# A change to a kernel

A Trainium2 kernel in raw Bass. Each change is traced through the code before it is run; then its result is given, and at the end why.

## The inputs

From the reference program:

~~~python
kernel_name = 'mk_adaln_ffn_d1_seqx_r2_d1fd78'
~~~

The reference program's inputs, by name, type and shape:

~~~text
x: float32 [8, 512, 1024]
cond_2048: float32 [8, 1024]
L0_cond_Wq: float32 [512, 512]
L0_cond_Wk: float32 [512, 512]
L0_cond_Wv: float32 [512, 512]
L0_cond_b: float32 [1]
L0_ffn_weight: int8 [1024, 1024]
L0_ffn_w_scale: float32 [1024, 1]
L0_ffn_bias: float32 [1024]
~~~

## The kernel

This version passes the check below.

~~~python
from contextlib import ExitStack
import concourse.bass as bass
from concourse import mybir
ALU = mybir.AluOpType
ACT = mybir.ActivationFunctionType
AX_X = mybir.AxisListType.X
F32 = mybir.dt.float32
F32R = mybir.dt.float32r
BF16 = mybir.dt.bfloat16
F16 = mybir.dt.float16
I8 = mybir.dt.int8
I32 = mybir.dt.int32
P = 128
B, C, T = 8, 512, 1024
H, DH = 16, 32
GH = P // DH
G = H // GH
STEPS = B * G
CT = C // P
TT = T // P
N = 512
QH = T // N
NEG = -1e30
LIFT = 2.0 ** 33
EPS = 1e-07
MAGIC = 1.5 * 2.0 ** 23
ROW_BIAS = 3 * DH
ROW_MAX = ROW_BIAS + 2
ROWS = ROW_MAX + 2
UNITS = QH * TT * GH
MAXES = GH * TT * QH
ROWMAXES = GH * TT // 2
NEGS = 2
BANKS = 3
SUMMED = TT - 2
RING = 8
MAX_SLOT = 12
PRODUCTS = (1, 0, 0, 0,  1, 0, 1, 1,  2, 1, 2, 2,  0, 1, 1, 1,  1, 1, 1, 1,  1, 1, 0, 0,  0, 1, 1, 1,  1, 1, 1, 1,
            1, 1, 1, 1,  1, 1, 1, 1,  1, 1, 2, 1,  1, 2, 1, 2,  1, 2, 1, 2,  1, 1, 1, 1,  1, 1, 1, 1,  1, 1, 1, 1)
assert sum(PRODUCTS) == MAXES
def wait(eng, sem, value):
    if not isinstance(value, int) or value > 0:
        eng.wait_ge(sem, value)
def max_products(s, par, t, main, ahead):
    if t >= MAX_SLOT:
        first = sum(PRODUCTS[MAX_SLOT:t])
        return [(s + 1, 1 - par, first + k) for k in range(PRODUCTS[t])] if ahead else []
    first = MAXES - sum(PRODUCTS[t:MAX_SLOT])
    return [(s, par, first + k) for k in range(PRODUCTS[t])] if main else []
def uses_before(n, per_step, s, each=1):
    if n >= BANKS:
        return each * per_step * s + each * (n - BANKS + 1)
    return each * per_step * (s - 1) + each * (max(k for k in range(per_step) if k % BANKS == n) + 1)
def project(nc, x, mask, wqT, wkT, wvT, qk_d, v_d, bias_d, cond_b, fw, wT, ws_rep, fb_rep, w_scale, f_bias):
    QHI, QLO, KHI, KLO = range(4)
    with ExitStack() as ctx:
        sb = lambda name, shape, dt: ctx.enter_context(nc.sbuf_tensor(name, shape, dt))
        sem = lambda name: ctx.enter_context(nc.semaphore(name))
        w_raw = sb("w_raw", [P, CT, C], F32)
        w_hi = sb("w_hi", [P, 3, CT, C], F32R)
        w_lo = sb("w_lo", [P, 3, CT, C], F32R)
        x_raw = sb("x_raw", [P, CT, T], F32)
        x_hi = sb("x_hi", [P, 2, CT, T], F32R)
        x_lo = sb("x_lo", [P, 2, CT, T], F32R)
        mask_rep = sb("mask_rep", [P, 2, T], F32)
        k_scaled = sb("k_scaled", [P, 2, N], F32)
        part_hi = sb("part_hi", [P, 2, T], F32R)
        part_lo = sb("part_lo", [P, 2, T], F32R)
        v_out = sb("v_out", [P, 2, C], F32)
        m8 = sb("m8", [B, T], F32)
        b8 = sb("b8", [B, 1], F32)
        bias8 = sb("bias8", [B, T], F32)
        bias_hi = sb("bias_hi", [B, T], F32R)
        bias_lo = m8[:, :].bitcast(F32R)
        banks = [ctx.enter_context(nc.psum_tensor(f"proj{i}", [P, N], F32)) for i in range(8)]
        w_loaded = sem("w_loaded")
        w_hi_done = sem("w_hi_done")
        w_lo_done = sem("w_lo_done")
        x_loaded = sem("x_loaded")
        mask_loaded = [sem(f"mask_loaded{i}") for i in range(2)]
        x_hi_done = sem("x_hi_done")
        x_lo_done = sem("x_lo_done")
        proj_done = sem("proj_done")
        q_hi_done = sem("q_hi_done")
        q_lo_done = sem("q_lo_done")
        k_scaled_done = sem("k_scaled_done")
        k_hi_done = sem("k_hi_done")
        k_lo_done = sem("k_lo_done")
        v_done = sem("v_done")
        part_stored = [sem(f"part_stored{i}") for i in range(2)]
        v_stored = [sem(f"v_stored{i}") for i in range(2)]
        small_loaded = sem("small_loaded")
        bias_a = sem("bias_a")
        bias_b = sem("bias_b")
        bias_c = sem("bias_c")
        bias_hi_done = sem("bias_hi_done")
        bias_lo_done = sem("bias_lo_done")
        bias_stored = sem("bias_stored")
        fw_loaded = sem("fw_loaded")
        fw_done = sem("fw_done")
        w8 = w_raw[:, :, :].rearrange("p a b -> p (a b)").bitcast(I8).rearrange("p (a b) -> p a b", a=TT)
        w8_words = w_raw[:, :, :].rearrange("p a b -> p (a b)").bitcast(I32).rearrange("p (a b) -> p a b", a=TT)
        weights = [wqT, wkT, wvT]
        GROUPS = 3 * TT
        STAGES = 2 * CT
        block = ctx.enter_context(nc.Block())
        def each_pair(eng, body):
            for b in range(2):
                body(b, b)
            with eng.Fori(1, B // 2) as pair:
                for par in range(2):
                    body(2 * pair + par, par)
        @block.sync
        def _(sp):
            sp.dma_start(m8[:, :], mask[:, :]).then_inc(small_loaded, 16)
            sp.dma_start(b8[:, :], cond_b.rearrange("(o n) -> o n", o=1).to_broadcast([B, 1])).then_inc(small_loaded, 16)
            for w in range(3):
                wait(sp, w_lo_done, w)
                sp.dma_start(w_raw[:, :, :], weights[w].rearrange("(a p) o -> p a o", p=P)).then_inc(w_loaded, 16)
                if w == 0:
                    sp.dma_start(x_raw[:, :, :], x[0:C, :].rearrange("(a p) t -> p a t", p=P)).then_inc(x_loaded, 16)
                    sp.dma_start(mask_rep[:, 0, :], mask[0:1, :].to_broadcast([P, T])).then_inc(mask_loaded[0], 16)
            sp.wait_ge(w_lo_done, 3)
            sp.dma_start(w8_words, wT.rearrange("(a p) n -> p a n", p=P)).then_inc(fw_loaded, 16)
            sp.dma_start(ws_rep[:, :], w_scale.rearrange("n o -> o n").to_broadcast([P, T])).then_inc(fw_loaded, 16)
            sp.dma_start(fb_rep[:, :], f_bias.rearrange("(o n) -> o n", o=1).to_broadcast([P, T])).then_inc(fw_loaded, 16)
            sp.wait_ge(bias_hi_done, 1)
            sp.wait_ge(bias_lo_done, 1)
            for g in range(G):
                for part, rows in ((0, bias_hi), (1, bias_lo)):
                    sp.dma_start(bias_d[part].rearrange("(b g) t -> g b t", g=G)[g], rows[:, :].bitcast(F32)).then_inc(bias_stored, 16)
            def batch(b, par, last=False):
                if not last:
                    sp.wait_ge(x_lo_done, CT * (b + 1))
                    sp.wait_ge(x_hi_done, CT * (b + 1))
                    sp.dma_start(x_raw[:, :, :], x[bass.ds((b + 1) * C, C), :].rearrange("(a p) t -> p a t", p=P)).then_inc(x_loaded, 16)
                    wait(sp, k_scaled_done, TT * b)
                    sp.dma_start(mask_rep[:, 1 - par, :], mask[bass.ds(b + 1, 1), :].to_broadcast([P, T])).then_inc(mask_loaded[1 - par], 16)
                for e in range(STAGES):
                    kind, g = divmod(e, CT)
                    done_hi, done_lo = ((q_hi_done, q_lo_done), (k_hi_done, k_lo_done))[kind]
                    sp.wait_ge(done_hi, TT * b + 2 * g + 2)
                    sp.wait_ge(done_lo, TT * b + 2 * g + 2)
                    rows = bass.ds((b * G + g) * P, P)
                    sp.dma_start(qk_d[2 * kind][rows, :], part_hi[:, e % 2, :].bitcast(F32)).then_inc(part_stored[e % 2], 16)
                    sp.dma_start(qk_d[2 * kind + 1][rows, :], part_lo[:, e % 2, :].bitcast(F32)).then_inc(part_stored[e % 2], 16)
                for tt in range(TT):
                    sp.wait_ge(v_done, TT * b + tt + 1)
                    sp.dma_start(v_d[bass.ds(b * G, G), :, tt, :].rearrange("g p o -> p g o"),
                                 v_out[:, tt % 2, :].rearrange("p (g o) -> p g o", g=G)).then_inc(v_stored[tt % 2], 16)
            for b in range(2):
                batch(b, b)
            with sp.Fori(1, B // 2 - 1) as pair:
                for par in range(2):
                    batch(2 * pair + par, par)
            batch(B - 2, 0)
            batch(B - 1, 1, last=True)
            sp.wait_ge(bias_stored, 16 * 2 * G)
            for i in range(2):
                sp.wait_ge(part_stored[i], 32 * B * STAGES // 2)
                sp.wait_ge(v_stored[i], 16 * B * TT // 2)
        @block.tensor
        def _(pe):
            def batch(b, par):
                for n in range(GROUPS):
                    kind, i = divmod(n, TT)
                    if isinstance(b, int) and b == 0 and i == 0:
                        pe.wait_ge(w_hi_done, kind + 1)
                        pe.wait_ge(w_lo_done, kind + 1)
                    if n == 0:
                        pe.wait_ge(x_hi_done, CT * (b + 1))
                        pe.wait_ge(x_lo_done, CT * (b + 1))
                    if kind == 0:
                        wait(pe, v_done, TT * (b - 1) + i + 1)
                    elif kind == 1:
                        pe.wait_ge(q_lo_done, TT * b + i + 1)
                    else:
                        pe.wait_ge(k_scaled_done, TT * b + i + 1)
                    terms = [(a, wp, xp) for a in range(CT) for wp, xp in ((w_hi, x_hi), (w_hi, x_lo), (w_lo, x_hi))]
                    for k, (a, wp, xp) in enumerate(terms):
                        if kind < 2:
                            g, th = divmod(i, 2)
                            lhsT = wp[:, kind, a, g * P:(g + 1) * P]
                            rhs = xp[:, par, a, th * N:(th + 1) * N]
                        else:
                            lhsT = xp[:, par, a, i * P:(i + 1) * P]
                            rhs = wp[:, kind, a, :]
                        mm = pe.matmul(banks[i][:, :], lhsT, rhs, start=(k == 0), stop=(k == len(terms) - 1))
                    mm.then_inc(proj_done, 1)
            each_pair(pe, batch)
        @block.scalar
        def _(act):
            def split_x(b, par):
                act.wait_ge(x_loaded, 16 * (b + 1))
                for a in range(CT):
                    if a == 0:
                        wait(act, proj_done, GROUPS * (b - 1))
                    nc.scalar.activation(x_hi[:, par, a, :], x_raw[:, a, :], ACT.Copy).then_inc(x_hi_done, 1)
            for w in range(3):
                act.wait_ge(w_loaded, 16 * (w + 1))
                nc.scalar.activation(w_hi[:, w, :, :], w_raw[:, :, :], ACT.Copy).then_inc(w_hi_done, 1)
                if w == 0:
                    split_x(0, 0)
            act.wait_ge(bias_c, 2)
            nc.scalar.activation(bias_hi[:, :], bias8[:, :], ACT.Copy).then_inc(bias_hi_done, 1)
            def batch(b, par, last=False):
                for n in range(GROUPS):
                    kind, i = divmod(n, TT)
                    g, th = divmod(i, 2)
                    half = slice(th * N, (th + 1) * N)
                    if kind < 2:
                        slot = (kind * CT + g) % 2
                        if th == 0:
                            wait(act, part_stored[slot], 32 * (b * STAGES // 2 + (kind * CT + g) // 2))
                    if kind == 0:
                        act.wait_ge(proj_done, GROUPS * b + n + 1)
                        nc.scalar.activation(part_hi[:, slot, half], banks[i][:, :], ACT.Copy).then_inc(q_hi_done, 1)
                    elif kind == 1:
                        act.wait_ge(k_scaled_done, TT * b + i + 1)
                        nc.scalar.activation(part_hi[:, slot, half], k_scaled[:, i % 2, :], ACT.Copy).then_inc(k_hi_done, 1)
                    else:
                        act.wait_ge(proj_done, GROUPS * b + n + 1)
                        wait(act, v_stored[i % 2], 16 * (b * TT // 2 + i // 2))
                        nc.scalar.activation(v_out[:, i % 2, :], banks[i][:, :], ACT.Copy).then_inc(v_done, 1)
                    if n == TT - 1 and not last:
                        split_x(b + 1, 1 - par)
            for b in range(2):
                batch(b, b)
            with act.Fori(1, B // 2 - 1) as pair:
                for par in range(2):
                    batch(2 * pair + par, par)
            batch(B - 2, 0)
            batch(B - 1, 1, last=True)
        @block.vector
        def _(dve):
            for w in range(3):
                dve.wait_ge(w_hi_done, w + 1)
                nc.vector.tensor_tensor(w_lo[:, w, :, :], w_raw[:, :, :], w_hi[:, w, :, :].bitcast(F32),
                                        ALU.subtract).then_inc(w_lo_done, 1)
                if w == 0:
                    dve.wait_ge(small_loaded, 32)
                    nc.vector.tensor_scalar(bias8[:, :], m8[:, :], -1.0, 1.0, ALU.mult, ALU.add).then_inc(bias_a, 1)
                    dve.wait_ge(bias_a, 1)
                    nc.vector.tensor_scalar(m8[:, :], m8[:, :], b8[:, 0:1], None, ALU.mult).then_inc(bias_b, 1)
                    dve.wait_ge(bias_b, 1)
                    nc.vector.scalar_tensor_tensor(bias8[:, :], bias8[:, :], NEG, m8[:, :],
                                                   ALU.mult, ALU.add).then_inc(bias_c, 1)
                    dve.wait_ge(bias_c, 1)
                    nc.vector.tensor_scalar(bias8[:, :], bias8[:, :], 1.0 / LIFT, None, ALU.mult).then_inc(bias_c, 1)
            dve.wait_ge(bias_hi_done, 1)
            nc.vector.tensor_tensor(bias_lo[:, :], bias8[:, :], bias_hi[:, :].bitcast(F32),
                                    ALU.subtract).then_inc(bias_lo_done, 1)
            dve.wait_ge(fw_loaded, 48)
            nc.vector.tensor_copy(fw[:, :, :], w8).then_inc(fw_done, 1)
            def batch(b, par):
                for i in range(TT):
                    g, th = divmod(i, 2)
                    dve.wait_ge(q_hi_done, TT * b + i + 1)
                    nc.vector.tensor_tensor(part_lo[:, g % 2, th * N:(th + 1) * N], banks[i][:, :],
                                            part_hi[:, g % 2, th * N:(th + 1) * N].bitcast(F32),
                                            ALU.subtract).then_inc(q_lo_done, 1)
                for i in range(TT):
                    th = i % 2
                    if i == 0:
                        dve.wait_ge(mask_loaded[par], 16 * (b // 2 + 1) if isinstance(b, int) else 8 * (b - par) + 16)
                    dve.wait_ge(proj_done, GROUPS * b + TT + i + 1)
                    wait(dve, k_lo_done, TT * b + i - 1)
                    nc.vector.scalar_tensor_tensor(k_scaled[:, i % 2, :], banks[i][:, :], float(DH) ** -0.5,
                                                   mask_rep[:, par, th * N:(th + 1) * N],
                                                   ALU.mult, ALU.mult).then_inc(k_scaled_done, 1)
            each_pair(dve, batch)
        @block.gpsimd
        def _(pool):
            def split_x(b, par):
                for a in range(CT):
                    pool.wait_ge(x_hi_done, CT * b + a + 1)
                    nc.gpsimd.tensor_tensor(x_lo[:, par, a, :], x_raw[:, a, :], x_hi[:, par, a, :].bitcast(F32),
                                            ALU.subtract).then_inc(x_lo_done, 1)
            split_x(0, 0)
            def batch(b, par, last=False):
                if not last:
                    split_x(b + 1, 1 - par)
                for i in range(TT):
                    g, th = divmod(i, 2)
                    pool.wait_ge(k_hi_done, TT * b + i + 1)
                    nc.gpsimd.tensor_tensor(part_lo[:, g % 2, th * N:(th + 1) * N], k_scaled[:, i % 2, :],
                                            part_hi[:, g % 2, th * N:(th + 1) * N].bitcast(F32),
                                            ALU.subtract).then_inc(k_lo_done, 1)
            for b in range(2):
                batch(b, b)
            with pool.Fori(1, B // 2 - 1) as pair:
                for par in range(2):
                    batch(2 * pair + par, par)
            batch(B - 2, 0)
            batch(B - 1, 1, last=True)
def attend(nc, x, qk_d, v_d, bias_d, recip_d, fw, ws_rep, fb_rep, out):
    with ExitStack() as ctx:
        sb = lambda name, shape, dt: ctx.enter_context(nc.sbuf_tensor(name, shape, dt))
        psum = lambda name: ctx.enter_context(nc.psum_tensor(name, [P, N], F32))
        sem = lambda name: ctx.enter_context(nc.semaphore(name))
        q_stack = [sb(f"q_stack{i}", [P, QH, GH, N], F32R) for i in range(2)]
        k_stack = [sb(f"k_stack{i}", [P, GH, T], F32R) for i in range(2)]
        v_in = sb("v_in", [P, 2, TT, P], F32)
        probs = sb("probs", [P, RING, GH, N], F32)
        acc = sb("acc", [P, QH, GH, N], F32)
        y_raw = sb("y_raw", [P, 2, N], F32)
        sums = sb("sums", [P, 2, N], F32)
        recips = sb("recips", [P, 2, GH * N // P], F32)
        y = sb("y", [P, T], F32)
        q_int = sb("q_int", [P, T], BF16)
        qT = sb("qT", [P, TT, P], BF16)
        absmax = sb("absmax", [P, 1], F32)
        scale = sb("scale", [P, 1], F32)
        inv_scale = sb("inv_scale", [P, 1], F32)
        prod = sb("prod", [P, 2, N], F32)
        half16 = sb("half16", [P, 2, N], F16)
        res = sb("res", [P, T], F32)
        neg_half = sb("neg_half", [P, 2, ROWMAXES, QH], F32)
        neg_max = sb("neg_max", [P, 2, ROWMAXES], F32)
        max_hi = sb("max_hi", [ROWMAXES, 2, P], F32R)
        max_lo = sb("max_lo", [ROWMAXES, 2, P], F32R)
        ident = sb("ident", [P, P], F32)
        ident16 = sb("ident16", [P, P], BF16)
        ones = sb("ones", [P, DH], F32)
        magic = sb("magic", [P, 2], F32)
        score = [psum(f"score{i}") for i in range(BANKS)]
        rowmax = [psum(f"rowmax{i}") for i in range(BANKS)]
        pv = psum("pv")
        misc = psum("misc")
        misc16 = misc[:, :].bitcast(BF16)
        const_set = sem("const_set")
        zeroed = sem("zeroed")
        k_loaded = [sem(f"k_loaded{i}") for i in range(2)]
        q1_loaded = [sem(f"q1_loaded{i}") for i in range(2)]
        q2_loaded = [sem(f"q2_loaded{i}") for i in range(2)]
        v_loaded = [sem(f"v_loaded{i}") for i in range(2)]
        res_loaded = sem("res_loaded")
        max_rows = [sem(f"max_rows{i}") for i in range(2)]
        out_stored = sem("out_stored")
        score_done = sem("score_done")
        rowmax_done = sem("rowmax_done")
        pv_done = sem("pv_done")
        maxT_done = sem("maxT_done")
        sum_done = sem("sum_done")
        qT_done = sem("qT_done")
        ffn_done = sem("ffn_done")
        exp_done = sem("exp_done")
        max_hi_done = sem("max_hi_done")
        y_raw_done = sem("y_raw_done")
        sums_out = sem("sums_out")
        qT_out = sem("qT_out")
        neg_half_done = sem("neg_half_done")
        neg_max_done = sem("neg_max_done")
        max_lo_done = sem("max_lo_done")
        sums_gathered = sem("sums_gathered")
        recip_done = sem("recip_done")
        recip_stored = sem("recip_stored")
        recip_spread = sem("recip_spread")
        y_done = sem("y_done")
        absmax_done = sem("absmax_done")
        scale_done = sem("scale_done")
        inv_done = sem("inv_done")
        rounded = sem("rounded")
        q_done = sem("q_done")
        prod_done = sem("prod_done")
        acc_done = sem("acc_done")
        pair_done = sem("pair_done")
        half_done = sem("half_done")
        res_done = sem("res_done")
        ADDS = SUMMED - 1
        LOADS_K = 16 * 5
        LOADS_Q = 16 * 3
        MAX_ROWS = 16 * 2
        block = ctx.enter_context(nc.Block())
        def all_steps(eng, body):
            body(-1, 1, main=False, prev=False)
            body(0, 0, prev=False)
            body(1, 1)
            body(2, 0)
            with eng.Fori(1, STEPS // 2 - 1) as pair:
                body(2 * pair + 1, 1)
                body(2 * pair + 2, 0)
            body(STEPS - 1, 1, ahead=False)
            body(STEPS, 0, main=False, ahead=False)
        def uses(s, par):
            return (s - par) // 2 + 1
        @block.sync
        def _(sp):
            def load_q(s, par, half, loaded):
                rows = lambda part: qk_d[part][bass.ds(s * P, P), half * N:(half + 1) * N].rearrange("(h r) t -> r h t", h=GH)
                for k, part in enumerate((0, 0, 1)):
                    sp.dma_start(q_stack[par][k * DH:(k + 1) * DH, half, :, :].bitcast(F32), rows(part)).then_inc(loaded[par], 16)
            def load_k(s, par):
                rows = lambda part: qk_d[part][bass.ds(s * P, P), :].rearrange("(h r) t -> r h t", h=GH)
                for k, part in enumerate((2, 3, 2)):
                    sp.dma_start(k_stack[par][k * DH:(k + 1) * DH, :, :].bitcast(F32), rows(part)).then_inc(k_loaded[par], 16)
                for part in range(2):
                    row = bias_d[part][bass.ds(s, 1), :].rearrange("o (h t) -> o h t", h=1).to_broadcast([1, GH, T])
                    sp.dma_start(k_stack[par][ROW_BIAS + part:ROW_BIAS + part + 1, :, :].bitcast(F32), row).then_inc(k_loaded[par], 16)
            def store_max(par, chunk):
                for part, rows in ((0, max_hi), (1, max_lo)):
                    dst = q_stack[par][ROW_MAX + part:ROW_MAX + part + 1, chunk, :, :]
                    sp.dma_start(dst.bitcast(F32), rows[:, chunk, :].bitcast(F32)).then_inc(max_rows[chunk], 16)
            def gather_sums(s, half):
                sp.wait_ge(sums_out, 2 * s + half + 1)
                sp.dma_start(recips[:, half, :], sums[0:P:DH, half, :]).then_inc(sums_gathered, 16)
            def spread_recips(s, half):
                sp.wait_ge(recip_done, 2 * s + half + 1)
                sp.dma_start(recip_d[half].rearrange("h (j c) -> (h j) c", j=DH), recips[:, half, :]).then_inc(recip_stored, 16)
                sp.wait_ge(recip_stored, 16 * (2 * s + half + 1))
                sp.dma_start(sums[:, half, :], recip_d[half].rearrange("h (o q) -> h o q", o=1).to_broadcast([GH, DH, N])).then_inc(recip_spread, 16)
            sp.wait_ge(const_set, 9)
            load_q(0, 0, 0, q1_loaded)
            load_k(0, 0)
            load_q(0, 0, 1, q2_loaded)
            sp.dma_start(v_in[:, 0, :, :], v_d[0]).then_inc(v_loaded[0], 16)
            load_q(1, 1, 0, q1_loaded)
            def step(s, par, prev=True, main=True, ahead=True):
                if main and ahead:
                    wait(sp, score_done, UNITS * s)
                    load_k(s + 1, 1 - par)
                    load_q(s + 1, 1 - par, 1, q2_loaded)
                    wait(sp, pv_done, QH * TT * s)
                    sp.dma_start(v_in[:, 1 - par, :, :], v_d[bass.ds(s + 1, 1)].rearrange("o p a c -> (o p) a c")).then_inc(v_loaded[1 - par], 16)
                if prev:
                    wait(sp, out_stored, 32 * (s - 1))
                    sp.dma_start(res[:, :], x[bass.ds((s - 1) * P, P), :]).then_inc(res_loaded, 16)
                if prev:
                    gather_sums(s - 1, 1)
                    spread_recips(s - 1, 1)
                if main:
                    sp.wait_ge(max_hi_done, 2 * s + 2)
                    sp.wait_ge(max_lo_done, 2 * s + 2)
                    store_max(par, 1)
                if main and not (isinstance(s, int) and s + 2 >= STEPS):
                    sp.wait_ge(score_done, UNITS * s + UNITS // 2)
                    load_q(s + 2, par, 0, q1_loaded)
                if prev:
                    for half in range(2):
                        sp.wait_ge(res_done, 2 * (s - 1) + half + 1)
                        sp.dma_start(out[bass.ds((s - 1) * P, P), half * N:(half + 1) * N],
                                     res[:, half * N:(half + 1) * N]).then_inc(out_stored, 16)
                if main:
                    gather_sums(s, 0)
                if ahead:
                    sp.wait_ge(max_hi_done, 2 * s + 3)
                    sp.wait_ge(max_lo_done, 2 * s + 3)
                    store_max(1 - par, 0)
                if main:
                    spread_recips(s, 0)
            step(-1, 1, main=False, prev=False)
            step(0, 0, prev=False)
            step(1, 1)
            step(2, 0)
            with sp.Fori(1, STEPS // 2 - 2) as pair:
                step(2 * pair + 1, 1)
                step(2 * pair + 2, 0)
            step(STEPS - 3, 1)
            step(STEPS - 2, 0)
            step(STEPS - 1, 1, ahead=False)
            step(STEPS, 0, main=False, ahead=False)
            sp.wait_ge(out_stored, 32 * STEPS)
        @block.tensor
        def _(pe):
            def scores(s, par, t):
                half, kt, h = t // (TT * GH), t // GH % TT, t % GH
                if t % (UNITS // 2) == 0:
                    pe.wait_ge(max_rows[half], MAX_ROWS * (s + 1))
                wait(pe, exp_done, uses_before(t, UNITS, s))
                pe.matmul(score[t % BANKS][:, :], k_stack[par][0:ROWS, h, kt * P:(kt + 1) * P],
                          q_stack[par][0:ROWS, half, h, :], start=True, stop=True).then_inc(score_done, 1)
            def row_max(s, par, m):
                i, half = divmod(m, 2)
                chunk, h, qt = i // ROWMAXES, i // GH % GH, i % GH
                if m == 0:
                    pe.wait_ge(k_loaded[par], LOADS_K * uses(s, par))
                    pe.wait_ge(q1_loaded[par], LOADS_Q * uses(s, par))
                if m == MAXES // 2:
                    pe.wait_ge(q2_loaded[par], LOADS_Q * uses(s, par))
                wait(pe, neg_half_done, uses_before(m, MAXES, s, NEGS))
                pe.matmul(rowmax[m % BANKS][:, :], q_stack[par][0:ROW_MAX, chunk, h, qt * P:(qt + 1) * P],
                               k_stack[par][0:ROW_MAX, h, half * N:(half + 1) * N], start=True, stop=True).then_inc(rowmax_done, 1)
            def weigh(s, par, kt):
                half = kt // TT
                pe.wait_ge(exp_done, UNITS * s + GH * (kt + 1))
                if kt == 0:
                    pe.wait_ge(v_loaded[par], 16 * uses(s, par))
                if kt % TT == 0:
                    wait(pe, y_raw_done, 2 * s + half)
                for h in range(GH):
                    mm = pe.matmul(pv[h * DH:(h + 1) * DH, :], v_in[:, par, kt % TT, h * DH:(h + 1) * DH],
                                   probs[:, kt % RING, h, :], start=(kt % TT == 0), stop=(kt % TT == TT - 1))
                mm.then_inc(pv_done, 1)
            def sum_rows(s, half, k):
                if k == 0:
                    term = probs[:, SUMMED, :, :]
                    pe.wait_ge(pair_done, GH * (2 * s + half + 1))
                else:
                    term = acc[:, half, :, :]
                    pe.wait_ge(acc_done, ADDS * (2 * s + half + 1))
                for h in range(GH):
                    mm = pe.matmul(misc[h * DH:(h + 1) * DH, :], ones[:, :], term[:, h, :], start=(k == 0), stop=(k == 1))
                if k == 1:
                    mm.then_inc(sum_done, 1)
            def turn_max(s, chunk):
                pe.wait_ge(neg_max_done, 2 * s + chunk + 1)
                pe.transpose(misc[0:ROWMAXES, 0:P], neg_max[:, chunk, :], ident[:, :]).then_inc(maxT_done, 1)
            def ffn(half, part):
                for tt in range(part * TT // 2, (part + 1) * TT // 2):
                    mm = pe.matmul(misc[:, :], qT[:, tt, :], fw[:, tt, half * N:(half + 1) * N],
                                   start=(tt == 0), stop=(tt == TT - 1))
                if part == 1:
                    mm.then_inc(ffn_done, 1)
            SUMS_0, SUMS_1 = (49, 51), (8, 10)
            def step(s, par, prev=True, main=True, ahead=True):
                for t in range(UNITS):
                    if main:
                        scores(s, par, t)
                    products = max_products(s, par, t, main, ahead)
                    for product in products[:1]:
                        row_max(*product)
                    if t == 3 and prev:
                        weigh(s - 1, 1 - par, QH * TT - 1)
                    if t % GH == GH - 1 and t > GH and main:
                        weigh(s, par, t // GH - 1)
                    if t == SUMS_1[0] and prev:
                        if main:
                            pe.wait_ge(max_lo_done, 2 * s + 1)
                        else:
                            pe.wait_ge(sums_out, 2 * s - 1)
                    if t in SUMS_1 and prev:
                        sum_rows(s - 1, 1, SUMS_1.index(t))
                    if t == 16 and main:
                        if prev:
                            pe.wait_ge(sums_out, 2 * s)
                        else:
                            pe.wait_ge(max_lo_done, 1)
                        turn_max(s, 1)
                    if t == 35 and prev:
                        pe.wait_ge(q_done, 2 * s)
                        if main:
                            pe.wait_ge(max_lo_done, 2 * s + 2)
                        else:
                            pe.wait_ge(sums_out, 2 * s)
                        for tt in range(TT):
                            tr = pe.transpose(misc16[:, tt * P:(tt + 1) * P], q_int[:, tt * P:(tt + 1) * P], ident16[:, :])
                        tr.then_inc(qT_done, 1)
                    if t == 40 and prev:
                        pe.wait_ge(qT_out, 2 * s)
                    if t in (40, 42) and prev:
                        ffn(0, (t - 40) // 2)
                    if t == 45 and prev:
                        pe.wait_ge(prod_done, 2 * s - 1)
                    if t in (45, 47) and prev:
                        ffn(1, (t - 45) // 2)
                    if t == SUMS_0[0] and main:
                        if prev:
                            pe.wait_ge(prod_done, 2 * s)
                        else:
                            pe.wait_ge(max_lo_done, 2 * s + 2)
                    if t in SUMS_0 and main:
                        sum_rows(s, 0, SUMS_0.index(t))
                    if t == 54 and ahead:
                        wait(pe, sums_out, 2 * s + 1)
                        turn_max(s + 1, 0)
                    for product in products[1:]:
                        row_max(*product)
            pe.wait_ge(const_set, 9)
            all_steps(pe, step)
        @block.scalar
        def _(act):
            def exps(s, t):
                half, kt, h = t // (TT * GH), t // GH % TT, t % GH
                if h == 0:
                    wait(act, pv_done, QH * TT * s + t // GH - RING + 1)
                    before = 2 * s + half
                    if kt < SUMMED:
                        wait(act, acc_done, ADDS * (before - 1) + max(kt, 1))
                    elif kt == SUMMED:
                        wait(act, sum_done, before)
                    else:
                        wait(act, pair_done, GH * before)
                act.wait_ge(score_done, UNITS * s + t + 1)
                nc.scalar.activation(probs[:, kt, h, :], score[t % BANKS][:, :], ACT.Exp).then_inc(exp_done, 1)
            def high_max(s, chunk):
                act.wait_ge(maxT_done, 2 * s + chunk + 1)
                wait(act, max_rows[chunk], MAX_ROWS * s)
                nc.scalar.activation(max_hi[:, chunk, :], misc[0:ROWMAXES, 0:P], ACT.Copy).then_inc(max_hi_done, 1)
            def take_y(s, half):
                act.wait_ge(pv_done, QH * TT * s + (half + 1) * TT)
                wait(act, y_done, 2 * (s - 1) + half + 1)
                nc.scalar.activation(y_raw[:, half, :], pv[:, :], ACT.Copy).then_inc(y_raw_done, 1)
            def take_sums(s, half):
                act.wait_ge(sum_done, 2 * s + half + 1)
                nc.scalar.activation(sums[:, half, :], misc[:, :], ACT.Copy).then_inc(sums_out, 1)
            def round_rows(s, half):
                cols = slice(half * N, (half + 1) * N)
                act.wait_ge(inv_done, s + 1)
                nc.scalar.activation(y[:, cols], y[:, cols], ACT.Identity, bias=magic[:, 0:1], scale=inv_scale[:, 0:1]).then_inc(rounded, 1)
            def make_ints(s, half):
                cols = slice(half * N, (half + 1) * N)
                act.wait_ge(rounded, 2 * s + half + 1)
                wait(act, qT_done, s)
                nc.scalar.activation(q_int[:, cols], y[:, cols], ACT.Identity, bias=magic[:, 1:2]).then_inc(q_done, 1)
            def take_qT(s, half):
                toks = slice(half * TT // 2, (half + 1) * TT // 2)
                act.wait_ge(qT_done, s + 1)
                wait(act, ffn_done, 2 * s)
                nc.scalar.activation(qT[:, toks, :], misc16[:, half * N:(half + 1) * N], ACT.Copy).then_inc(qT_out, 1)
            def step(s, par, prev=True, main=True, ahead=True):
                for t in range(UNITS):
                    if main:
                        exps(s, t)
                    if t == 4 and prev:
                        take_y(s - 1, 1)
                    if t == 11 and prev:
                        take_sums(s - 1, 1)
                    if t == 17 and main:
                        high_max(s, 1)
                    if t in (27, 29) and prev:
                        round_rows(s - 1, (t - 27) // 2)
                    if t in (31, 33) and prev:
                        make_ints(s - 1, (t - 31) // 2)
                    if t == 36 and main:
                        take_y(s, 0)
                    if t in (37, 38) and prev:
                        take_qT(s - 1, t - 37)
                    if t == 52 and main:
                        take_sums(s, 0)
                    if t == 55 and ahead:
                        high_max(s + 1, 0)
            act.wait_ge(const_set, 9)
            all_steps(act, step)
        @block.vector
        def _(dve):
            for stack in q_stack:
                nc.vector.memset(stack[ROW_BIAS:P, :, :, :].bitcast(F32), LIFT).then_inc(const_set, 1)
            for stack in k_stack:
                nc.vector.memset(stack[ROW_BIAS:P, :, :].bitcast(F32), 1.0).then_inc(const_set, 1)
            nc.vector.memset(ones[:, :], 1.0).then_inc(const_set, 1)
            nc.vector.memset(magic[:, 0:1], MAGIC).then_inc(const_set, 1)
            nc.vector.memset(magic[:, 1:2], -MAGIC).then_inc(const_set, 1)
            def reduce(s, m):
                chunk, i, half = m // (MAXES // 2), m // QH % ROWMAXES, m % QH
                dve.wait_ge(rowmax_done, MAXES * s + m + 1)
                nc.vector.tensor_reduce(neg_half[:, chunk, i, half:half + 1], rowmax[m % BANKS][:, :],
                                        AX_X, ALU.max, negate=True).then_inc(neg_half_done, NEGS)
            def join_halves(s, chunk):
                dve.wait_ge(neg_half_done, NEGS * MAXES * s + NEGS * (chunk + 1) * MAXES // 2)
                nc.vector.tensor_tensor(neg_max[:, chunk, :], neg_half[:, chunk, :, 0], neg_half[:, chunk, :, 1],
                                        ALU.min).then_inc(neg_max_done, 1)
            def low_max(s, chunk):
                dve.wait_ge(max_hi_done, 2 * s + chunk + 1)
                nc.vector.tensor_tensor(max_lo[:, chunk, :], misc[0:ROWMAXES, 0:P],
                                        max_hi[:, chunk, :].bitcast(F32), ALU.subtract).then_inc(max_lo_done, 1)
            def recip(s, half):
                dve.wait_ge(sums_gathered, 16 * (2 * s + half + 1))
                nc.vector.reciprocal(recips[:, half, :], recips[:, half, :]).then_inc(recip_done, 1)
            def add_pair(s, half, h):
                if h == 0:
                    dve.wait_ge(exp_done, UNITS * s + (half + 1) * UNITS // 2)
                    dve.wait_ge(pv_done, QH * TT * s + half * TT + SUMMED + 1)
                nc.vector.tensor_tensor(probs[:, SUMMED, h, :], probs[:, SUMMED, h, :], probs[:, SUMMED + 1, h, :],
                                        ALU.add).then_inc(pair_done, 1)
            def normalise(s, half):
                dve.wait_ge(recip_spread, 16 * (2 * s + half + 1))
                dve.wait_ge(y_raw_done, 2 * s + half + 1)
                if half == 0:
                    wait(dve, q_done, 2 * s)
                nc.vector.tensor_tensor(y[:, half * N:(half + 1) * N], y_raw[:, half, :], sums[:, half, :],
                                        ALU.mult).then_inc(y_done, 1)
            def scales(s):
                dve.wait_ge(y_done, 2 * s + 2)
                nc.vector.tensor_reduce(absmax[:, :], y[:, :], AX_X, ALU.max, apply_absolute_value=True).then_inc(absmax_done, 1)
                dve.wait_ge(absmax_done, s + 1)
                wait(dve, prod_done, 2 * s)
                nc.vector.tensor_scalar(scale[:, :], absmax[:, :], EPS, 1.0 / 127.0, ALU.max, ALU.mult).then_inc(scale_done, 1)
                dve.wait_ge(scale_done, s + 1)
                nc.vector.reciprocal(inv_scale[:, :], scale[:, :]).then_inc(inv_done, 1)
            def scale_product(s, half):
                dve.wait_ge(ffn_done, 2 * s + half + 1)
                wait(dve, half_done, 2 * (s - 1) + half + 1)
                nc.vector.scalar_tensor_tensor(prod[:, half, :], misc[:, :], scale[:, 0:1],
                                               ws_rep[:, half * N:(half + 1) * N], ALU.mult, ALU.mult).then_inc(prod_done, 1)
            PAIRS_0 = (36, 38, 40, 42)
            def step(s, par, prev=True, main=True, ahead=True):
                for t in range(UNITS):
                    if t in range(2, 2 + GH) and prev:
                        add_pair(s - 1, 1, t - 2)
                    if t == 18 and main:
                        low_max(s, 1)
                    if t == 14 and prev:
                        recip(s - 1, 1)
                    if t == 22 and prev:
                        normalise(s - 1, 1)
                    if t == 23 and prev:
                        scales(s - 1)
                    if t in PAIRS_0 and main:
                        add_pair(s, 0, PAIRS_0.index(t))
                    if t == 43 and prev:
                        scale_product(s - 1, 0)
                    if t == 48 and prev:
                        scale_product(s - 1, 1)
                    if t == 56 and ahead:
                        low_max(s + 1, 0)
                    if t == 58 and main:
                        recip(s, 0)
                    if t == 12 and prev:
                        normalise(s - 1, 0)
                    for own, _, m in max_products(s, par, t, main, ahead):
                        reduce(own, m)
                        if m % (MAXES // 2) == MAXES // 2 - 1:
                            join_halves(own, m // (MAXES // 2))
            all_steps(dve, step)
        @block.gpsimd
        def _(pool):
            for eye in (ident, ident16):
                nc.gpsimd.memset(eye[:, :], 0.0).then_inc(zeroed, 1)
            for k, eye in enumerate((ident, ident16)):
                pool.wait_ge(zeroed, 2)
                nc.gpsimd.affine_select(out=eye[:, :], in_=eye[:, :], compare_op=ALU.not_equal, fill=1.0, base=0,
                                        pattern=[[-1, P]], channel_multiplier=1).then_inc(const_set, 1)
            def add(s, half, k):
                unit = half * TT + k
                pool.wait_ge(exp_done, UNITS * s + GH * (unit + 1))
                if k == 1:
                    wait(pool, sum_done, 2 * (s - 1) + half + 1)
                    first = probs[:, 0, :, :]
                else:
                    pool.wait_ge(acc_done, ADDS * (2 * s + half) + k - 1)
                    first = acc[:, half, :, :]
                nc.gpsimd.tensor_tensor(acc[:, half, :, :], first, probs[:, k, :, :], ALU.add).then_inc(acc_done, 1)
            def finish(s, half):
                cols = slice(half * N, (half + 1) * N)
                pool.wait_ge(prod_done, 2 * s + half + 1)
                nc.gpsimd.tensor_tensor(half16[:, half, :], prod[:, half, :], fb_rep[:, cols], ALU.add).then_inc(half_done, 1)
                pool.wait_ge(half_done, 2 * s + half + 1)
                pool.wait_ge(res_loaded, 16 * (s + 1))
                nc.gpsimd.tensor_tensor(res[:, cols], res[:, cols], half16[:, half, :], ALU.add).then_inc(res_done, 1)
            def step(s, par, prev=True, main=True, ahead=True):
                if main:
                    for k in range(1, SUMMED):
                        add(s, 0, k)
                    add(s, 1, 1)
                if prev:
                    for half in range(2):
                        finish(s - 1, half)
                if main:
                    for k in range(2, SUMMED):
                        add(s, 1, k)
            all_steps(pool, step)
def program(nc, x, mask, wqT, wkT, wvT, cond_b, wT, w_scale, f_bias, out):
    x = x.rearrange("b c t -> (b c) t")
    out = out.rearrange("b c t -> (b c) t")
    qk_d = [nc.dram_tensor(f"qk_part{i}", [B * C, T], F32, kind="Internal").ap() for i in range(4)]
    v_d = nc.dram_tensor("v_steps", [STEPS, P, TT, P], F32, kind="Internal").ap()
    bias_d = [nc.dram_tensor(f"bias_part{i}", [STEPS, T], F32, kind="Internal").ap() for i in range(2)]
    recip_d = nc.dram_tensor("recips_by_head", [QH, GH, N], F32, kind="Internal").ap()
    with ExitStack() as ctx:
        fw = ctx.enter_context(nc.sbuf_tensor("fw", [P, TT, T], BF16))
        ws_rep = ctx.enter_context(nc.sbuf_tensor("ws_rep", [P, T], F32))
        fb_rep = ctx.enter_context(nc.sbuf_tensor("fb_rep", [P, T], F32))
        project(nc, x, mask, wqT, wkT, wvT, qk_d, v_d, bias_d, cond_b, fw, wT, ws_rep, fb_rep, w_scale, f_bias)
        attend(nc, x, qk_d, v_d, bias_d, recip_d, fw, ws_rep, fb_rep, out)
def kernel(x, cond_2048, L0_cond_Wq, L0_cond_Wk, L0_cond_Wv, L0_cond_b, L0_ffn_weight, L0_ffn_w_scale, L0_ffn_bias):
    import numpy as np
    import concourse.bacc as bacc
    from concourse.bass_utils import run_bass_kernel_spmd
    nc = bacc.Bacc("TRN2", target_bir_lowering=False, num_devices=1)
    laid_out = {
        "x": x, "mask": cond_2048,
        "wqT": np.asarray(L0_cond_Wq).T, "wkT": np.asarray(L0_cond_Wk).T, "wvT": np.asarray(L0_cond_Wv).T,
        "cond_b": L0_cond_b, "wT": np.ascontiguousarray(np.asarray(L0_ffn_weight).T).view(np.int32),
        "w_scale": L0_ffn_w_scale, "f_bias": L0_ffn_bias,
    }
    arrays, aps = {}, []
    for name, a in laid_out.items():
        a = np.ascontiguousarray(a)
        arrays[name] = a
        aps.append(nc.dram_tensor(name, a.shape, mybir.dt.from_np(a.dtype), kind="ExternalInput").ap())
    aps.append(nc.dram_tensor("out", (B, C, T), F32, kind="ExternalOutput").ap())
    program(nc, *aps)
    r = run_bass_kernel_spmd(nc, [arrays], core_ids=[0])
    return r.results[0]["out"]
~~~

## The check

Each version is built for the chip and then run in the instruction-level simulator with its race detector on. The run must end, and the outputs must be finite and agree with the reference within bounds. A version can fail by a data race, a semaphore race, a deadlock, NaN or inf, wrong values, a read of memory that it has not written, or a refusal by the build. The simulator fills memory that was never written with NaN and refuses most reads of bytes that still belong to an earlier tile. The race detector takes semaphore waits and drains, with what follows from them, as order. Queue order serves between TensorE's matmuls and transposes, except in the row-tile case below; on another engine it does not order a compute instruction's write after an earlier compute instruction's read, whatever the distance. It also counts as data races, when nothing orders them, two engines on one PSUM bank and 32-partition quadrant, reads included; two matmuls from different row tiles of one tiling mode into one bank and quadrant; and two Pool instructions in which different Q7 cores both read or both write the same 16 partitions, the cores being counted from each operand's start partition. A wait on an engine's compute instruction covers its earlier compute instructions. Most reads of SBUF or PSUM bytes last written under another tensor's name are refused, padding included.

## Change 1, to the kernel above

~~~diff
--- before.py
+++ after.py
@@ -35,8 +35,8 @@
 SUMMED = TT - 2
 RING = 8
 MAX_SLOT = 12
-PRODUCTS = (1, 0, 0, 0,  1, 0, 1, 1,  2, 1, 2, 2,  0, 1, 1, 1,  1, 1, 1, 1,  1, 1, 0, 0,  0, 1, 1, 1,  1, 1, 1, 1,
-            1, 1, 1, 1,  1, 1, 1, 1,  1, 1, 2, 1,  1, 2, 1, 2,  1, 2, 1, 2,  1, 1, 1, 1,  1, 1, 1, 1,  1, 1, 1, 1)
+PRODUCTS = (1, 1, 0, 1,  0, 1, 0, 1,  2, 1, 2, 2,  1, 1, 1, 1,  1, 0, 1, 1,  1, 1, 0, 0,  0, 1, 1, 1,  1, 1, 1, 1,
+            1, 1, 1, 1,  1, 1, 1, 1,  1, 1, 2, 1,  1, 2, 1, 2,  1, 1, 2, 1,  1, 1, 1, 1,  1, 1, 1, 1,  1, 1, 1, 1)
 assert sum(PRODUCTS) == MAXES
 def wait(eng, sem, value):
     if not isinstance(value, int) or value > 0:
@@ -493,11 +493,11 @@
                 mm.then_inc(pv_done, 1)
             def sum_rows(s, half, k):
                 if k == 0:
+                    term = acc[:, half, :, :]
+                    pe.wait_ge(acc_done, ADDS * (2 * s + half + 1))
+                else:
                     term = probs[:, SUMMED, :, :]
                     pe.wait_ge(pair_done, GH * (2 * s + half + 1))
-                else:
-                    term = acc[:, half, :, :]
-                    pe.wait_ge(acc_done, ADDS * (2 * s + half + 1))
                 for h in range(GH):
                     mm = pe.matmul(misc[h * DH:(h + 1) * DH, :], ones[:, :], term[:, h, :], start=(k == 0), stop=(k == 1))
                 if k == 1:
@@ -511,7 +511,7 @@
                                    start=(tt == 0), stop=(tt == TT - 1))
                 if part == 1:
                     mm.then_inc(ffn_done, 1)
-            SUMS_0, SUMS_1 = (49, 51), (8, 10)
+            SUMS_0, SUMS_1 = (50, 52), (8, 10)
             def step(s, par, prev=True, main=True, ahead=True):
                 for t in range(UNITS):
                     if main:
@@ -560,7 +560,7 @@
                             pe.wait_ge(max_lo_done, 2 * s + 2)
                     if t in SUMS_0 and main:
                         sum_rows(s, 0, SUMS_0.index(t))
-                    if t == 54 and ahead:
+                    if t == 55 and ahead:
                         wait(pe, sums_out, 2 * s + 1)
                         turn_max(s + 1, 0)
                     for product in products[1:]:
@@ -625,9 +625,9 @@
                         take_y(s, 0)
                     if t in (37, 38) and prev:
                         take_qT(s - 1, t - 37)
-                    if t == 52 and main:
+                    if t == 53 and main:
                         take_sums(s, 0)
-                    if t == 55 and ahead:
+                    if t == 56 and ahead:
                         high_max(s + 1, 0)
             act.wait_ge(const_set, 9)
             all_steps(act, step)
@@ -682,11 +682,11 @@
                 wait(dve, half_done, 2 * (s - 1) + half + 1)
                 nc.vector.scalar_tensor_tensor(prod[:, half, :], misc[:, :], scale[:, 0:1],
                                                ws_rep[:, half * N:(half + 1) * N], ALU.mult, ALU.mult).then_inc(prod_done, 1)
-            PAIRS_0 = (36, 38, 40, 42)
+            PAIRS_0, PAIRS_1 = (36, 38, 40, 42), (2, 4, 6, 8)
             def step(s, par, prev=True, main=True, ahead=True):
                 for t in range(UNITS):
-                    if t in range(2, 2 + GH) and prev:
-                        add_pair(s - 1, 1, t - 2)
+                    if t in PAIRS_1 and prev:
+                        add_pair(s - 1, 1, PAIRS_1.index(t))
                     if t == 18 and main:
                         low_max(s, 1)
                     if t == 14 and prev:
@@ -701,11 +701,11 @@
                         scale_product(s - 1, 0)
                     if t == 48 and prev:
                         scale_product(s - 1, 1)
-                    if t == 56 and ahead:
+                    if t == 57 and ahead:
                         low_max(s + 1, 0)
                     if t == 58 and main:
                         recip(s, 0)
-                    if t == 12 and prev:
+                    if t == 16 and prev:
                         normalise(s - 1, 0)
                     for own, _, m in max_products(s, par, t, main, ahead):
                         reduce(own, m)
@@ -741,12 +741,13 @@
                 if main:
                     for k in range(1, SUMMED):
                         add(s, 0, k)
-                    add(s, 1, 1)
+                    for k in (1, 2):
+                        add(s, 1, k)
                 if prev:
                     for half in range(2):
                         finish(s - 1, half)
                 if main:
-                    for k in range(2, SUMMED):
+                    for k in range(3, SUMMED):
                         add(s, 1, k)
             all_steps(pool, step)
 def program(nc, x, mask, wqT, wkT, wvT, cond_b, wT, w_scale, f_bias, out):
~~~

### Trace

1. The diff, hunk by hunk.
 - `PRODUCTS` is redistributed over the 64 slots (row-max products on PE, reduces on DVE).
 - `sum_rows` swaps its terms: k=0 reads `acc` behind `acc_done`, k=1 reads `probs[:, SUMMED]` behind `pair_done`. Bank `misc`.
 - `SUMS_0` goes from (49, 51) to (50, 52) on PE.
 - `turn_max(s + 1, 0)` goes from slot 54 to 55 on PE.
 - ACT `take_sums(s, 0)` goes 52 to 53, and `high_max(s + 1, 0)` 55 to 56.
 - DVE `add_pair(s - 1, 1, ·)` goes from slots 2-5 to 2, 4, 6, 8.
 - DVE `low_max(s + 1, 0)` goes 56 to 57.
 - DVE `normalise(s - 1, 0)` goes 12 to 16 (`recip_spread`, `y_raw_done`, `q_done`, `y_done`).
 - Pool does `add(s, 1, 2)` before `finish(s - 1, ·)`.

2. `PRODUCTS`. Slots 0-11: 1+1+0+1+0+1+0+1+2+1+2+2 = 12. Slots 12-31: 4+3+2+3+4 = 16. Slots 32-63: 4+4+5+6+5+4+4+4 = 36. The sum is 64, so the assert holds. A step's own products are then m = 52..63 in slots 0-11, the ahead ones 0..51. The ahead count reaches 24 after slot 39, 29 after 43, 30 at 44 and 32 at 45, so `join_halves(s + 1, 0)` runs at slot 45, ahead of `turn_max` at 55. m = 63 falls at slot 11, ahead of `turn_max(s, 1)` at 16. PE and DVE use the same table and each keeps m in order.

3. Could the bank rotation stall? `row_max` m needs reduces through m-3. DVE has done those unless it is blocked at its own waits: slot 14 on `sums_gathered`, 43 and 48 on `ffn_done`. These depend on PE slots 10, 42 and 47, which PE passes with products only up to those slots. DVE therefore never waits on a later PE slot than PE can reach.

4. `sum_rows` swapped. For half 1 of s-1, PE at slot 8 waits `acc_done` 5*(2s) = 10s, met by Pool's `add(s-1, 1, 5)`, which needs exponentials only up to 64(s-1)+56. At slot 10 it waits `pair_done` 8s, from DVE slots 2, 4, 6, 8. Reduces between those slots use products PE issued at slots up to 8. `start=(k == 0)` still opens the group and `sum_done` still follows k=1. The matmuls complete in order, so `sum_done` covers both the `acc` read and the `probs` read. Hence Pool's `sum_done` wait before overwriting `acc`, and ACT's `wait(act, sum_done, before)` before overwriting `probs[6]`, remain sufficient.

5. `misc` owners in a step: sums 8/10, take_sums 11, turn 16, high 17, low 18, transposes 35, take_qT 37-38, ffn 40-47, products 43 and 48, sums 50/52, take_sums 53, turn 55, high 56, low 57. Each hand-over has its wait: `prod_done` 2s stands at `t == SUMS_0[0]` and moves to 50; `sums_out` 2s+1 moves with 55; `max_lo_done` 2s+1 at the next slot 8. No other `misc` writer sits between 50 and 52. This closes.

6. `add_pair` spread out. The first one keeps `exp_done` 64s and `pv_done` 16s-1. Overwriting `probs[7]` at ACT slot 28 waits `pair_done` 8s, all four adds. No new access is exposed.

7. Pool. `add(s, 1, 2)` waits `exp_done` 64s+44 and its own `acc_done` 10s+6. Score 43 needs exponentials through 64s+41 only, and PE's next wait on the tail, `prod_done` 2s-1 at slot 45, depends on DVE. That product waits `half_done` for s-2, which Pool finished in the previous step. The `acc_done` order is unchanged. No cycle.

8. `normalise(s - 1, 0)` at 16. DVE's order is now `recip(s - 1, 1)` at 14, then `normalise(s - 1, 0)` at 16, where it was normalise 12, recip 14. Its wait is `dve.wait_ge(recip_spread, 16 * (2 * s + half + 1))`; for s=1 (head step 0) that is 16. Who increments `recip_spread`? SP's spread DMAs: `spread_recips(0, 0)` at the end of SP step 0, bringing 1..16, and `spread_recips(0, 1)` in SP step 1, bringing 17..32. Can the second be in flight before the first has finished?

9. SP between the two: loads for step 2 behind `score_done` 64 and `pv_done` 16, the `res` load, `gather_sums(0, 1)` on `sums_out` 2, then `recip_done` 2, the `recip_d` store, `recip_stored` 32, the second spread. None waits `recip_spread`. `sums_out` 2 comes from ACT slot 11, behind PE sums at 8 and 10, neither of which needs half 0's spread. `recip_done` 2 comes from DVE slot 14. In the old order DVE had already waited for `recip_spread` 16 at slot 12 before issuing that reciprocal, so the second spread could only follow the first's completion. In the new order the reciprocal precedes that wait and the link is gone.

10. Does the common SP queue order the two DMAs? The Trainium skill's DMA page says completion is not FIFO per issuing engine, and that two DMAs in flight sharing one semaphore can satisfy a wait with a mix of their engine increments. To the check, the second spread may thus contribute to the count of 16 in place of the first, which fills the `sums[:, 0, :]` that `normalise` reads. `y_raw_done` and `q_done` say nothing of that DMA. For s=3 the pair is 16*5 = 80 against a second spread to 96: the same overlap in every step with `prev`.

11. Weighing: every other move closes. Values would probably come out right in simulated timing, and no deadlock arises. The forecast is a semaphore race on `recip_spread`.

Verdict before the run: it fails with a semaphore race (chance of passing: 6 in 100).

### Result

The version failed with a semaphore race.

~~~text
SemaphoreRace: SP (I-3084) increments semaphore 160:recip_spread from 16 to 32 and is not ordered after DVE (I-8336)'s wait for it >= 16, which can be met by SP (I-3066) (incremented it to 16) and also by this update: on hardware the wait may pass after either.
~~~

## Trying a fix

Steps 8 to 10 found it: SP (I-3084) is the half-1 spread raising `recip_spread` from 16 to 32, SP (I-3066) the half-0 spread, and DVE (I-8336) `normalise(0, 0)`'s wait. `spread_recips` needs a wait for earlier spreads; this leaves `normalise` at slot 16.

~~~diff
--- before.py
+++ after.py
@@ -409,4 +409,5 @@
                 sp.dma_start(recip_d[half].rearrange("h (j c) -> (h j) c", j=DH), recips[:, half, :]).then_inc(recip_stored, 16)
                 sp.wait_ge(recip_stored, 16 * (2 * s + half + 1))
+                wait(sp, recip_spread, 16 * (2 * s + half))
                 sp.dma_start(sums[:, half, :], recip_d[half].rearrange("h (o q) -> h o q", o=1).to_broadcast([GH, DH, N])).then_inc(recip_spread, 16)
             sp.wait_ge(const_set, 9)
~~~

Each spread now follows the full count of all earlier ones, so its increments come after those that `normalise` counts, in the head, the loop and the tail. The count is 0 for the first spread, where `wait` emits nothing. An earlier spread depends on nothing after it, so no cycle forms. The remaining risk is a second fault among the moved `misc`, `acc` or `probs` accesses, though their waits close on recount. Chance of passing: 90 in 100.

The patched version passed the check.

The run confirms the cure, though not on a chip: every spread is now issued after the full count of the earlier ones. It holds SP's later DMAs behind the added wait. Before half-0 spreads the wait adds nothing, as `normalise(s - 1, 1)` already precedes `recip(s, 0)`. One semaphore per half would be another mend. No hunk was tested alone.

## Why change 1 failed

An increment that a wait does not count is safe if ordered after the wait, or after the increments it counted (simulator's rule). Before the change `normalise(s - 1, 0)` waited at slot 12, ahead of the reciprocal at slot 14, which gave the first order. On a chip, by the Trainium skill's DMA page, two DMAs in flight that share a semaphore can meet a wait early; here the gather, reciprocal and store stand between the two spreads.

The trace in hindsight. The forecast was right: steps 8, 9 and 10 are the deciding ones, and they hold. Step 3 is inexact: at m = 0 `uses_before` asks for all 64 reduces of the step before, not only those through m-3, and its list of DVE waits leaves out others, such as the add pairs, `normalise` and `low_max`. For the three waits it lists its conclusion is not harmed, since m = 63 is reduced at slot 11, ahead of them. In the patched version the half-0 spread has landed before the second can add to the count. The moves of steps 2 to 7 (product table, swapped sum terms, `misc` schedule, spread pair adds, earlier Pool add) all stand unaltered in the patched version, which passed with them together.

To carry over. When a wait is moved later past an instruction on its own engine, check whether that instruction's increment releases, directly or through other engines, a further increment of the semaphore waited on. The wait's earlier place may have been the only thing that ordered that increment; without it, a cure is to order the increment after those that the wait counts or after the wait itself, or to give it a semaphore of its own.
